# Final residual sum: eight staging buffers instead of four, the second four allocated and loaded when the phase starts

A Trainium2 kernel in raw Bass, reviewed for correctness before it was run.

## The reference

~~~python
import numpy as np
import jax
import jax.numpy as jnp
def _softmax(x, axis=-1):
    return jax.nn.softmax(x, axis=axis)
def _gelu(x):
    return jax.nn.gelu(x, approximate=True)
def _silu(x):
    return jax.nn.silu(x)
def _sigmoid(x):
    return jax.nn.sigmoid(x)
def _layernorm(x, axis=-1, eps=1e-05):
    m = jnp.mean(x, axis=axis, keepdims=True)
    v = jnp.var(x, axis=axis, keepdims=True)
    return (x - m) / jnp.sqrt(v + eps)
def _scatter_add(tgt, idx, src, axis=0):
    return tgt.at[idx].add(src)
def _segment_sum(src, seg, n):
    return jax.ops.segment_sum(src, seg, n)
kernel_name = 'mk_conv_preact_d4_conv_nchw128_r2_f963cf'
def setup_inputs(seed: int=0):
    np.random.seed(seed)
    _w = jnp.asarray
    def _rec_inputs():
        import jax
        import jax.numpy as jnp
        _gk = jax.random.key(seed)
        x = -0.000125 + 0.9999 * jax.random.normal(jax.random.fold_in(_gk, 1), (16, 64, 64, 64), jnp.float32)
        return x
    x = _rec_inputs()
    def _L0_conv_setup():
        import jax, jax.numpy as jnp
        import numpy as np
        STRIDE = 1
        PADDING = 1
        key = jax.random.key(seed)
        ks = jax.random.split(key, 5)
        B, C_in, C_out, K, KS, H, W, HID = (16, 64, 64, 4, 3, 64, 64, 32)
        return {'x': jax.random.normal(ks[0], (B, C_in, H, W), dtype=jnp.float32), 'experts': jax.random.normal(ks[1], (K, C_out, C_in, KS, KS), dtype=jnp.float32) * 0.02, 'bias': jnp.zeros((K, C_out), dtype=jnp.float32), 'w1': jax.random.normal(ks[2], (HID, C_in), dtype=jnp.float32) * 0.05, 'b1': jnp.zeros((HID,), dtype=jnp.float32), 'w2': jax.random.normal(ks[3], (K, HID), dtype=jnp.float32) * 0.05, 'b2': jnp.zeros((K,), dtype=jnp.float32)}
    _L0_conv_all = _L0_conv_setup()
    _L0_conv_in = {k: v for k, v in _L0_conv_all.items() if k in ('experts', 'bias', 'w1', 'b1', 'w2', 'b2')}
    del _L0_conv_all
    def _L1_conv_setup():
        import jax, jax.numpy as jnp
        import numpy as np
        import math
        C = 64
        KSIZE = 9
        PAD = KSIZE // 2
        def _conv1d(v, w, b):
            y = jax.lax.conv_general_dilated(v, w, window_strides=(1,), padding=[(PAD, PAD)], dimension_numbers=('NCH', 'OIH', 'NCH'))
            return y + b[None, :, None]
        def _sweep(x, w, b, axis, reverse):
            rows = jnp.moveaxis(x, axis, 0)
            if reverse:
                rows = rows[::-1]
            def step(prev, row):
                new = row + jax.nn.relu(_conv1d(prev, w, b))
                return (new, new)
            _, rest = jax.lax.scan(step, rows[0], rows[1:])
            out = jnp.concatenate([rows[:1], rest], axis=0)
            if reverse:
                out = out[::-1]
            return jnp.moveaxis(out, 0, axis)
        key = jax.random.key(seed)
        ks = jax.random.split(key, 9)
        B, H, W = (32, 36, 100)
        bound = math.sqrt(2.0 / (C * 9 * 5))
        x = jax.random.normal(ks[0], (B, C, H, W), dtype=jnp.float32)
        def wgt(k):
            return jax.random.uniform(k, (C, C, KSIZE), dtype=jnp.float32, minval=-bound, maxval=bound)
        def bia(k):
            return 0.01 * jax.random.normal(k, (C,), dtype=jnp.float32)
        return {'x': x, 'w_d': wgt(ks[1]), 'b_d': bia(ks[2]), 'w_u': wgt(ks[3]), 'b_u': bia(ks[4]), 'w_r': wgt(ks[5]), 'b_r': bia(ks[6]), 'w_l': wgt(ks[7]), 'b_l': bia(ks[8])}
    _L1_conv_all = _L1_conv_setup()
    _L1_conv_in = {k: v for k, v in _L1_conv_all.items() if k in ('w_d', 'b_d', 'w_u', 'b_u', 'w_r', 'b_r', 'w_l', 'b_l')}
    del _L1_conv_all
    def _L2_conv_setup():
        import jax, jax.numpy as jnp
        import numpy as np
        from jax import lax
        BASE = 10000.0
        def _rope(x):
            b, h, w, c = x.shape
            k_max = c // 2
            theta = 1.0 / BASE ** (jnp.arange(k_max, dtype=x.dtype) / k_max)
            angles = jnp.arange(h, dtype=x.dtype)[:, None] * theta
            cos = jnp.cos(angles)[None, None]
            sin = jnp.sin(angles)[None, None]
            xr = x.reshape(b, h, w, k_max, 2)
            re, im = (xr[..., 0], xr[..., 1])
            out = jnp.stack([re * cos - im * sin, re * sin + im * cos], axis=-1)
            return out.reshape(b, h, w, c)
        key = jax.random.key(seed)
        k1, k2, k3 = jax.random.split(key, 3)
        B, C, H, W = (8, 64, 80, 80)
        x = jax.random.normal(k1, (B, C, H, W), dtype=jnp.float32)
        qk_w = jax.random.normal(k2, (2 * C, C), dtype=jnp.float32) * 0.02
        qk_b = jnp.zeros((2 * C,), dtype=jnp.float32)
        lepe_w = jax.random.normal(k3, (C, 1, 3, 3), dtype=jnp.float32) * 0.1
        lepe_b = jnp.zeros((C,), dtype=jnp.float32)
        return {'x': x, 'qk_w': qk_w, 'qk_b': qk_b, 'lepe_w': lepe_w, 'lepe_b': lepe_b, 'num_heads': 8}
    _L2_conv_all = _L2_conv_setup()
    _L2_conv_in = {k: v for k, v in _L2_conv_all.items() if k in ('qk_w', 'qk_b', 'lepe_w', 'lepe_b')}
    del _L2_conv_all
    def _L3_conv_setup():
        import jax, jax.numpy as jnp
        import numpy as np
        import math
        C = 64
        KSIZE = 9
        PAD = KSIZE // 2
        def _conv1d(v, w, b):
            y = jax.lax.conv_general_dilated(v, w, window_strides=(1,), padding=[(PAD, PAD)], dimension_numbers=('NCH', 'OIH', 'NCH'))
            return y + b[None, :, None]
        def _sweep(x, w, b, axis, reverse):
            rows = jnp.moveaxis(x, axis, 0)
            if reverse:
                rows = rows[::-1]
            def step(prev, row):
                new = row + jax.nn.relu(_conv1d(prev, w, b))
                return (new, new)
            _, rest = jax.lax.scan(step, rows[0], rows[1:])
            out = jnp.concatenate([rows[:1], rest], axis=0)
            if reverse:
                out = out[::-1]
            return jnp.moveaxis(out, 0, axis)
        key = jax.random.key(seed)
        ks = jax.random.split(key, 9)
        B, H, W = (32, 36, 100)
        bound = math.sqrt(2.0 / (C * 9 * 5))
        x = jax.random.normal(ks[0], (B, C, H, W), dtype=jnp.float32)
        def wgt(k):
            return jax.random.uniform(k, (C, C, KSIZE), dtype=jnp.float32, minval=-bound, maxval=bound)
        def bia(k):
            return 0.01 * jax.random.normal(k, (C,), dtype=jnp.float32)
        return {'x': x, 'w_d': wgt(ks[1]), 'b_d': bia(ks[2]), 'w_u': wgt(ks[3]), 'b_u': bia(ks[4]), 'w_r': wgt(ks[5]), 'b_r': bia(ks[6]), 'w_l': wgt(ks[7]), 'b_l': bia(ks[8])}
    _L3_conv_all = _L3_conv_setup()
    _L3_conv_in = {k: v for k, v in _L3_conv_all.items() if k in ('w_d', 'b_d', 'w_u', 'b_u', 'w_r', 'b_r', 'w_l', 'b_l')}
    del _L3_conv_all
    return {'x': x, 'L0_conv_experts': _L0_conv_in['experts'], 'L0_conv_bias': _L0_conv_in['bias'], 'L0_conv_w1': _L0_conv_in['w1'], 'L0_conv_b1': _L0_conv_in['b1'], 'L0_conv_w2': _L0_conv_in['w2'], 'L0_conv_b2': _L0_conv_in['b2'], 'L1_conv_w_d': _L1_conv_in['w_d'], 'L1_conv_b_d': _L1_conv_in['b_d'], 'L1_conv_w_u': _L1_conv_in['w_u'], 'L1_conv_b_u': _L1_conv_in['b_u'], 'L1_conv_w_r': _L1_conv_in['w_r'], 'L1_conv_b_r': _L1_conv_in['b_r'], 'L1_conv_w_l': _L1_conv_in['w_l'], 'L1_conv_b_l': _L1_conv_in['b_l'], 'L2_conv_qk_w': _L2_conv_in['qk_w'], 'L2_conv_qk_b': _L2_conv_in['qk_b'], 'L2_conv_lepe_w': _L2_conv_in['lepe_w'], 'L2_conv_lepe_b': _L2_conv_in['lepe_b'], 'L3_conv_w_d': _L3_conv_in['w_d'], 'L3_conv_b_d': _L3_conv_in['b_d'], 'L3_conv_w_u': _L3_conv_in['w_u'], 'L3_conv_b_u': _L3_conv_in['b_u'], 'L3_conv_w_r': _L3_conv_in['w_r'], 'L3_conv_b_r': _L3_conv_in['b_r'], 'L3_conv_w_l': _L3_conv_in['w_l'], 'L3_conv_b_l': _L3_conv_in['b_l']}
def reference(x, L0_conv_experts, L0_conv_bias, L0_conv_w1, L0_conv_b1, L0_conv_w2, L0_conv_b2, L1_conv_w_d, L1_conv_b_d, L1_conv_w_u, L1_conv_b_u, L1_conv_w_r, L1_conv_b_r, L1_conv_w_l, L1_conv_b_l, L2_conv_qk_w, L2_conv_qk_b, L2_conv_lepe_w, L2_conv_lepe_b, L3_conv_w_d, L3_conv_b_d, L3_conv_w_u, L3_conv_b_u, L3_conv_w_r, L3_conv_b_r, L3_conv_w_l, L3_conv_b_l):
    import jax
    import jax.numpy as jnp
    def _L0_conv_ref(x, experts, bias, w1, b1, w2, b2):
        import jax, jax.numpy as jnp
        import numpy as np
        STRIDE = 1
        PADDING = 1
        g = jnp.mean(x, axis=(2, 3))
        h = jax.nn.relu(g @ w1.T + b1)
        alpha = jax.nn.softmax(h @ w2.T + b2, axis=-1)
        weff = jnp.einsum('bk,koihw->boihw', alpha, experts)
        beff = jnp.einsum('bk,ko->bo', alpha, bias)
        pad = [(PADDING, PADDING), (PADDING, PADDING)]
        def conv_one(xi, wi):
            return jax.lax.conv_general_dilated(xi[None], wi, window_strides=(STRIDE, STRIDE), padding=pad, dimension_numbers=('NCHW', 'OIHW', 'NCHW'))[0]
        out = jax.vmap(conv_one)(x, weff)
        return out + beff[:, :, None, None]
    def _L1_conv_ref(x, w_d, b_d, w_u, b_u, w_r, b_r, w_l, b_l):
        import jax, jax.numpy as jnp
        import numpy as np
        import math
        C = 64
        KSIZE = 9
        PAD = KSIZE // 2
        def _conv1d(v, w, b):
            y = jax.lax.conv_general_dilated(v, w, window_strides=(1,), padding=[(PAD, PAD)], dimension_numbers=('NCH', 'OIH', 'NCH'))
            return y + b[None, :, None]
        def _sweep(x, w, b, axis, reverse):
            rows = jnp.moveaxis(x, axis, 0)
            if reverse:
                rows = rows[::-1]
            def step(prev, row):
                new = row + jax.nn.relu(_conv1d(prev, w, b))
                return (new, new)
            _, rest = jax.lax.scan(step, rows[0], rows[1:])
            out = jnp.concatenate([rows[:1], rest], axis=0)
            if reverse:
                out = out[::-1]
            return jnp.moveaxis(out, 0, axis)
        out = _sweep(x, w_d, b_d, axis=2, reverse=False)
        out = _sweep(out, w_u, b_u, axis=2, reverse=True)
        out = _sweep(out, w_r, b_r, axis=3, reverse=False)
        out = _sweep(out, w_l, b_l, axis=3, reverse=True)
        return out
    def _L2_conv_ref(x, qk_w, qk_b, lepe_w, lepe_b, num_heads):
        import jax, jax.numpy as jnp
        import numpy as np
        from jax import lax
        BASE = 10000.0
        def _rope(x):
            b, h, w, c = x.shape
            k_max = c // 2
            theta = 1.0 / BASE ** (jnp.arange(k_max, dtype=x.dtype) / k_max)
            angles = jnp.arange(h, dtype=x.dtype)[:, None] * theta
            cos = jnp.cos(angles)[None, None]
            sin = jnp.sin(angles)[None, None]
            xr = x.reshape(b, h, w, k_max, 2)
            re, im = (xr[..., 0], xr[..., 1])
            out = jnp.stack([re * cos - im * sin, re * sin + im * cos], axis=-1)
            return out.reshape(b, h, w, c)
        b, c, H, W = x.shape
        n = H * W
        hd = c // num_heads
        xf = x.reshape(b, n, c)
        qk = (xf @ qk_w.T + qk_b).reshape(b, n, 2, c)
        q = jax.nn.elu(qk[:, :, 0]) + 1.0
        k = jax.nn.elu(qk[:, :, 1]) + 1.0
        v = xf
        q_rope = _rope(q.reshape(b, H, W, c)).reshape(b, n, num_heads, hd).transpose(0, 2, 1, 3)
        k_rope = _rope(k.reshape(b, H, W, c)).reshape(b, n, num_heads, hd).transpose(0, 2, 1, 3)
        qh = q.reshape(b, n, num_heads, hd).transpose(0, 2, 1, 3)
        kh = k.reshape(b, n, num_heads, hd).transpose(0, 2, 1, 3)
        vh = v.reshape(b, n, num_heads, hd).transpose(0, 2, 1, 3)
        z = 1.0 / (jnp.einsum('bhnd,bhd->bhn', qh, kh.mean(axis=2)) + 1e-06)
        scale = float(n) ** (-0.5)
        kv = jnp.einsum('bhnd,bhne->bhde', k_rope * scale, vh * scale)
        out = jnp.einsum('bhnd,bhde->bhne', q_rope, kv) * z[..., None]
        out = out.transpose(0, 2, 1, 3).reshape(b, n, c)
        vimg = vh.transpose(0, 2, 1, 3).reshape(b, H, W, c).transpose(0, 3, 1, 2)
        lepe = lax.conv_general_dilated(vimg, lepe_w, (1, 1), 'SAME', feature_group_count=c)
        lepe = lepe + lepe_b[None, :, None, None]
        out = out + lepe.transpose(0, 2, 3, 1).reshape(b, n, c)
        return out.transpose(0, 2, 1).reshape(b, c, H, W)
    def _L3_conv_ref(x, w_d, b_d, w_u, b_u, w_r, b_r, w_l, b_l):
        import jax, jax.numpy as jnp
        import numpy as np
        import math
        C = 64
        KSIZE = 9
        PAD = KSIZE // 2
        def _conv1d(v, w, b):
            y = jax.lax.conv_general_dilated(v, w, window_strides=(1,), padding=[(PAD, PAD)], dimension_numbers=('NCH', 'OIH', 'NCH'))
            return y + b[None, :, None]
        def _sweep(x, w, b, axis, reverse):
            rows = jnp.moveaxis(x, axis, 0)
            if reverse:
                rows = rows[::-1]
            def step(prev, row):
                new = row + jax.nn.relu(_conv1d(prev, w, b))
                return (new, new)
            _, rest = jax.lax.scan(step, rows[0], rows[1:])
            out = jnp.concatenate([rows[:1], rest], axis=0)
            if reverse:
                out = out[::-1]
            return jnp.moveaxis(out, 0, axis)
        out = _sweep(x, w_d, b_d, axis=2, reverse=False)
        out = _sweep(out, w_u, b_u, axis=2, reverse=True)
        out = _sweep(out, w_r, b_r, axis=3, reverse=False)
        out = _sweep(out, w_l, b_l, axis=3, reverse=True)
        return out
    def _gn(v, G=32, eps=1e-05):
        B_, C_, H_, W_ = v.shape
        g = v.reshape(B_, G, C_ // G, H_, W_)
        m = jnp.mean(g, axis=(2, 3, 4), keepdims=True)
        s = jnp.var(g, axis=(2, 3, 4), keepdims=True)
        return ((g - m) / jnp.sqrt(s + eps)).reshape(v.shape)
    def _ln_c(v, eps=1e-06):
        m = jnp.mean(v, axis=1, keepdims=True)
        s = jnp.var(v, axis=1, keepdims=True)
        return (v - m) / jnp.sqrt(s + eps)
    def _ln_t(v, eps=1e-05):
        m = jnp.mean(v, axis=-1, keepdims=True)
        s = jnp.var(v, axis=-1, keepdims=True)
        return (v - m) / jnp.sqrt(s + eps)
    def _to_tokens(v):
        B_, C_, H_, W_ = v.shape
        return v.reshape(B_, C_, H_ * W_).transpose(0, 2, 1)
    def _from_tokens(t, like):
        B_, C_, H_, W_ = like.shape
        return t.transpose(0, 2, 1).reshape(B_, C_, H_, W_)
    x = x + _L0_conv_ref(_gn(x), L0_conv_experts, L0_conv_bias, L0_conv_w1, L0_conv_b1, L0_conv_w2, L0_conv_b2)
    x = x + _L1_conv_ref(_gn(x), L1_conv_w_d, L1_conv_b_d, L1_conv_w_u, L1_conv_b_u, L1_conv_w_r, L1_conv_b_r, L1_conv_w_l, L1_conv_b_l)
    x = x + _L2_conv_ref(_gn(x), L2_conv_qk_w, L2_conv_qk_b, L2_conv_lepe_w, L2_conv_lepe_b, 8)
    x = x + _L3_conv_ref(_gn(x), L3_conv_w_d, L3_conv_b_d, L3_conv_w_u, L3_conv_b_u, L3_conv_w_r, L3_conv_b_r, L3_conv_w_l, L3_conv_b_l)
    return x
_drawn_inputs = setup_inputs
def setup_inputs(seed=0):
    import zlib
    import numpy as np
    out = dict(_drawn_inputs(seed))
    spreads = {'L0_conv_bias': (0.0, 0.1),
     'L0_conv_b1': (0.0, 0.8),
     'L0_conv_b2': (0.0, 0.474),
     'L2_conv_qk_b': (0.0, 2.0),
     'L2_conv_lepe_b': (0.0, 0.1)}
    factors = {'L0_conv_w1': 64.0,
     'L0_conv_w2': 8.0,
     'L1_conv_b_d': 8.0,
     'L1_conv_b_u': 8.0,
     'L1_conv_b_r': 8.0,
     'L1_conv_b_l': 8.0,
     'L2_conv_qk_w': 36.511,
     'L3_conv_b_d': 27.844,
     'L3_conv_b_u': 29.037,
     'L3_conv_b_r': 23.955,
     'L3_conv_b_l': 27.096}
    for name, (base, spread) in spreads.items():
        noise = np.random.default_rng([zlib.crc32(name.encode()), seed]).standard_normal(out[name].shape)
        drawn = base * np.exp(spread * noise) if base else spread * noise
        out[name] = jnp.asarray(drawn.astype(out[name].dtype))
    for name, factor in factors.items():
        out[name] = (out[name] * factor).astype(out[name].dtype)
    return out
~~~

## The kernel before

This version passed the check below.

Parts that the change does not touch are left out, as marked.

~~~python
from contextlib import ExitStack
import concourse.bass as bass
from concourse import mybir
P = 128
B, C, H, W = 16, 64, 64, 64
HALF = 64
J = 32
GROUPS = 32
KTAPS = 9
NBLK = 5
NB = B // 2
PADJ = 2
STEPS = 63
F32 = mybir.dt.float32
F32R = mybir.dt.float32r
I32 = mybir.dt.int32
ALU = mybir.AluOpType
ACT = mybir.ActivationFunctionType
AX_X = mybir.AxisListType.X
def semaphores(nc, ctx, tag):
    taken = []
    def sem(name):
        taken.append(nc.alloc_semaphore(name=f"{tag}_{name}"))
        return taken[-1]
    def clear():
        nc.clear_and_free_semaphores(taken)
        nc.all_engine_barrier()
    ctx.callback(clear)
    return sem
def sweep_pair(nc, ctx, S, base, w_taps, biases, tag):
    def sb(name, shape, dt=F32):
        return ctx.enter_context(nc.sbuf_tensor(f"{tag}_{name}", shape, dt))
    sem = semaphores(nc, ctx, tag)
    w_raw = sb("w_raw", [P, 2, NBLK * P])
    w_hi = sb("w_hi", [P, 2, NBLK * P], F32R)
# ... lines 36 to 41 left out
    conv = [ctx.enter_context(nc.psum_tensor(f"{tag}_conv{p}", [P, 512], F32)) for p in range(2)]
# ... lines 43 to 56 left out
    with nc.Block() as block:
# ... lines 58 to 125 left out
        def _(pe):
            pe.wait_ge(w_ready, 1)
            for k in range(2):
                with pe.Fori(0, STEPS) as i:
                    step = pe.snap(i + (k * STEPS + 1))
                    for p in range(2):
# ... lines 132 to 141 left out
                        mm.then_inc(conv_done[p], 1)
def relayout(nc, ctx, S, tag):
    sem = semaphores(nc, ctx, tag)
    moved = [sem(f"moved_{e}") for e in ("dve", "act")]
    def quarter(b, pw, ph):
# ... lines 147 to 169 left out
CH = 4
CB = J // CH
WP = W + 2
KE = 4
HID = 32
PER_LOOP = 29
XN = [4, 7, 10, 14]
PER = 4
TURNS = 3
GN_EPS = 1e-5
# ... lines 180 to 195 left out
NEWTON_STEPS = 11
# ... lines 197 to 208 left out
def dyn_conv(nc, ctx, S, x_in, x1_out, experts, bias_k, w1, b1, w2, b2, group_avg):
    def sb(name, shape, dt=F32):
        return ctx.enter_context(nc.sbuf_tensor(f"dc_{name}", shape, dt))
    sem = semaphores(nc, ctx, "dc")
    raw = [sb(f"raw{u}", [P, J, W]) for u in range(PER)]
    xn = S[:, 0, :, :].rearrange("p a b -> p (a b)").rearrange("p (u m i w) -> p u m i w", u=2, m=2, i=CB)
# ... lines 215 to 237 left out
    conv = [ctx.enter_context(nc.psum_tensor(f"dc_conv{u}", [P, 512], F32)) for u in range(2)]
    tiny = ctx.enter_context(nc.psum_tensor("dc_tiny", [P, 512], F32))
# ... lines 240 to 251 left out
    RES, INP, BOTH = slice(0, 1), slice(1, 2), slice(0, 2)
# ... lines 253 to 552 left out
HEADS, HD = 8, 8
QR = 8
PE_TAPS = [(1, 1), (0, 1), (2, 1), (0, 0)]
DVE_TAPS = [(1, 0), (1, 2), (0, 2), (2, 0), (2, 2)]
def attention(nc, ctx, S, x1, x2, x3, consts, cos_k, sin_k, cos_q, sin_q, wqk, bqk, lepe_w, lepe_b):
    def sb(name, shape, dt=F32):
        return ctx.enter_context(nc.sbuf_tensor(f"at_{name}", shape, dt))
    sem = semaphores(nc, ctx, "at")
    xr = sb("xr", [P, J, W])
    G = sb("G", [P, J, W])
    T = sb("T", [P, J + 2, C])
# ... lines 564 to 594 left out
    bank = lambda name: ctx.enter_context(nc.psum_tensor(f"at_ps_{name}", [P, 512], F32))
# ... lines 596 to 612 left out
    RES, INP = 0, 1
# ... lines 614 to 644 left out
    with nc.Block() as block:
        @block.sync
        def _(sp):
# ... lines 648 to 659 left out
            def sample(m):
# ... lines 661 to 678 left out
                for g in range(2):
                    for q in range(2):
                        dst = x3[bass.ds(m * -1 + (B - 1), 1), q * HALF:(q + 1) * HALF, :].rearrange(
                            "a p (i w) -> (a p) i w", i=J)[:, :, g * J:(g + 1) * J]
                        src = res[g * HALF:(g + 1) * HALF, :, :].rearrange("p (i q) w -> p q i w", q=2)[:, q]
# ... lines 684 to 923 left out
                nc.vector.bn_stats(bn[:, kind, q, :], x).then_inc(dve_step, 1)
                chain.count += 1
            def stats(kind):
                dve.wait_ge(dve_step, chain.offset + chain.count)
                c = slice(kind, kind + 1)
                chain.carry(pause)
                chain.step(nc.vector.bn_aggr(mv[:, kind, :], bn[:, kind, :, :]))
                chain.step(nc.vector.tensor_tensor(sq[:, c], mv[:, c, 0], mv[:, c, 0], ALU.mult))
                nc.vector.tensor_copy(me[:, c, 0], mv[:, c, 0])
                nc.vector.tensor_tensor(me[:, c, 1], sq[:, c], mv[:, c, 1], ALU.add).then_inc(me_ready[kind], 1)
            def group_var(kind, r):
                c = slice(kind, kind + 1)
                dve.wait_ge(group_done[kind], r + 1)
                chain.step(nc.vector.tensor_copy(gs[:, c, :], group_ps[:, c, :]))
                chain.step(nc.vector.tensor_tensor(sq[:, c], gs[:, c, 0], gs[:, c, 0], ALU.mult))
                chain.step(nc.vector.scalar_tensor_tensor(out=var[:, c], in0=gs[:, c, 1], scalar=GN_EPS, in1=sq[:, c],
                                                          op0=ALU.add, op1=ALU.subtract))
                rsqrt_guess(nc, chain, guess[:, c], sq[:, c], var[:, c]).then_inc(var_ready[kind], 1)
            def group_affine(kind, r):
                c = slice(kind, kind + 1)
                dve.wait_ge(rstd_ready[kind], r + 1)
                nc.vector.scalar_tensor_tensor(out=affine[:, 1, c], in0=gs[:, c, 0], scalar=-1.0,
                                               in1=affine[:, 0, c], op0=ALU.mult, op1=ALU.mult).then_inc(affine_ready[kind], 1)
            def add_x1(m):
                dve.wait_ge(x1_in, m * 16 + 16)
                nc.vector.tensor_tensor(xr[:, :, :], xr[:, :, :],
                                        S[:, bass.ds(m * -1 + (B - 1), 1), :, :].rearrange("p a w i -> p i (a w)"),
                                        ALU.add).then_inc(x2_ready, 1)
            def input_stats(m, quarters):
                if quarters[0] == 0:
                    dve.wait_ge(x2_ready, m + 1)
                for q in quarters:
                    part_stats(INP, xr[:, q * 8:(q + 1) * 8, :].rearrange("p i w -> p (i w)"), q)
            def result_stats(m, quarters):
                if quarters[0] == 0:
                    dve.wait_ge(out_added, m * 4 + 4)
                for q in quarters:
                    part_stats(RES, res[:, q * 16:(q + 1) * 16, :].rearrange("p i w -> p (i w)"), q)
            def to_slot(m):
                group_affine(RES, m)
                dve.wait_ge(affine_ready[RES], m + 1)
                for pw in range(2):
                    dst, src, scale, shift = slot_move(m, 0, pw)
                    nc.vector.tensor_scalar(dst, src, scale, shift, ALU.mult, ALU.add).then_inc(s_done, 8)
            def k_bias(m, b):
                g = m * 4 + b
                dve.wait_ge(k_done, g + 1)
                wait_from(dve, kv_done, g - 1)
                nc.vector.tensor_tensor(kt[b % 2][:, :, :], tk_ps[b % 2][:, :].rearrange("p (i j) -> p i j", i=8),
                                        bk[:, :].unsqueeze(1).to_broadcast([P, 8, W]), ALU.add).then_inc(kt_ready, 1)
            def k_finish(m, b):
                g = m * 4 + b
                k = kt[b % 2]
                dve.wait_ge(kr_ready, g + 1)
                nc.vector.scalar_tensor_tensor(out=k[:, :, :], in0=ke[b % 2][:, :, :], scalar=1.0, in1=k[:, :, :],
                                               op0=ALU.min, op1=ALU.add).then_inc(kk_ready, 1)
                dve.wait_ge(kk_ready, g + 1)
                wait_from(dve, kv_done, g - 1)
                if b == 0:
                    wait_from(dve, out_added, m * 4)
                if b == 1:
                    wait_from(dve, out_done, m * 4)
                nc.vector.tensor_tensor(pairs(kcs[b % 2][:, :, 0, :]), pairs(k[:, :, :]), table(0, b), ALU.mult).then_inc(kc_ready, 1)
            def q_elu(m, c):
                g = m * 4 + c
                q = qe[c % 2]
                dve.wait_ge(qr_ready, g + 1)
                nc.vector.scalar_tensor_tensor(out=q[:, :, :], in0=q[:, :, :], scalar=1.0, in1=qr[c % 2][:, :, :],
                                               op0=ALU.min, op1=ALU.add).then_inc(qq_ready, 1)
            def normaliser(m, c):
                dve.wait_ge(z_done, m * 4 + (c + 1))
                chain.step(nc.vector.tensor_scalar(rz[:, :, :], zt_ps, 1e-6, None, ALU.add))
                nc.vector.reciprocal(rz[:, :, :], rz[:, :, :]).then_inc(rz_ready, 1)
            def q_scale(m, c):
                g = m * 4 + c
                q = qe[c % 2]
                dve.wait_ge(zb_done, g + 1)
                nc.vector.tensor_tensor(q[:, :, :], q[:, :, :], bank_rows(zb_ps), ALU.mult).then_inc(qz_ready, 1)
                dve.wait_ge(qz_ready, g + 1)
                nc.vector.tensor_tensor(qr[c % 2][:, :, :], q[:, :, :], angle(0, c), ALU.mult).then_inc(qc_ready, 1)
            def taps(m, c, which):
                for i in which:
                    t = DVE_TAPS[i]
                    out, x = tap_views(t, c, lepe[c % 2])
                    w = lw[:, 3 * t[0] + t[1]:3 * t[0] + t[1] + 1]
                    if i == 0:
                        wait_from(dve, out_added, m * 4 + (c - 1))
                        tap = nc.vector.tensor_scalar(out, x, w, lb, ALU.mult, ALU.add)
                    else:
                        tap = nc.vector.scalar_tensor_tensor(out=out, in0=x, scalar=w, in1=out, op0=ALU.mult, op1=ALU.add)
                    if i < len(DVE_TAPS) - 1:
                        chain.step(tap)
                    else:
                        tap.then_inc(taps_done, 1)
            def lepe_sum(m, c):
                g = m * 4 + c
                dve.wait_ge(taps_done, g + 1)
                dve.wait_ge(out_done, g + 1)
                nc.vector.tensor_tensor(lepe[c % 2], lepe[c % 2], bank_rows(out_ps[c % 2]), ALU.add).then_inc(lepe_ready, 1)
            def weights(m):
                dve.wait_ge(rot_done, m + 1)
                chain.step(nc.vector.tensor_copy(ks, ks_ps))
                nc.vector.tensor_scalar(km[:, :], mask[:, 0:P:HD], ks, None, ALU.mult).then_inc(km_ready, 1)
                for i in range(2):
                    nc.vector.tensor_tensor(kvw[:, i, :].rearrange("p (g e) -> p g e", g=2),
                                            rot_ps[i].unsqueeze(1).to_broadcast([P, 2, W]),
                                            mask.rearrange("p (g e) -> p g e", g=2), ALU.mult).then_inc(kvw_ready, 1)
            def sample(m):
                k_bias(m, 0)
                if not first(m):
                    result_stats(m - 1, (0, 1))
                k_bias(m, 1)
                k_finish(m, 0)
                if not first(m):
                    result_stats(m - 1, (2, 3))
                k_finish(m, 1)
                if not first(m):
                    stats(RES)
                k_bias(m, 2)
                if not first(m):
                    group_var(RES, m - 1)
                k_finish(m, 2)
                k_bias(m, 3)
                k_finish(m, 3)
                if not last(m):
                    add_x1(m + 1)
                if not first(m):
                    to_slot(m - 1)
                dve.wait_ge(kv_done, m * 4 + 4)
                chain.step(nc.vector.tensor_copy(ks, ksp_ps))
                nc.vector.tensor_copy(ab[:, :], ab_ps[:, 0:W]).then_inc(ab_ready, 1)
                for c in range(4):
                    q_elu(m, c)
                    taps(m, c, (0, 1))
                    if c == 0 and not last(m):
                        input_stats(m + 1, (0, 1))
                    if c == 0:
                        weights(m)
                    normaliser(m, c)
                    taps(m, c, (2,))
                    if c >= 1:
                        lepe_sum(m, c - 1)
                    if c == 2 and not last(m):
                        group_var(INP, m + 1)
                    if c == 3 and not last(m):
                        group_affine(INP, m + 1)
                    taps(m, c, (3, 4))
                    q_scale(m, c)
                    if c == 1 and not last(m):
                        input_stats(m + 1, (2, 3))
                        stats(INP)
                lepe_sum(m, 3)
            nc.vector.memset(wq[:, :], 0.0).then_inc(set_up, 1)
            nc.vector.memset(wk[:, :], 0.0).then_inc(set_up, 1)
            nc.vector.memset(T[:, :, :], 0.0).then_inc(set_up, 1)
            nc.vector.memset(ones[:, :], 1.0).then_inc(set_up, 1)
            nc.vector.memset(three_halves, 1.5).then_inc(set_up, 1)
            nc.vector.memset(pause, 1.0).then_inc(set_up, 1)
            dve.wait_ge(consts_in, 16 * 16)
            for i, t in enumerate(PE_TAPS):
                w = lw[:, 3 * t[0] + t[1]:3 * t[0] + t[1] + 1]
                nc.vector.tensor_scalar(diag[:, i, :], ident, w, None, ALU.mult).then_inc(set_up, 1)
            add_x1(0)
            input_stats(0, (0, 1, 2, 3))
            stats(INP)
            group_var(INP, 0)
            group_affine(INP, 0)
            walk(dve, sample, chain, AT_LOOP)
            result_stats(B - 1, (0, 1, 2, 3))
            stats(RES)
            group_var(RES, B - 1)
            to_slot(B - 1)
AT_LOOP = 46
def attention_constants():
    import numpy as np
    p = np.arange(P)
    j, g = p % HALF, p // HALF
    avg = (j[:, None] // 2 == j[None] // 2) * 0.25
    ident = np.eye(P)
    mask = (g[:, None] == g[None]) * (j[:, None] // HD == j[None] // HD) / float(H * W)
    rot1, rot2 = np.zeros((P, P)), np.zeros((P, P))
    for d in range(W):
        for out in (d, d + HALF):
            even = d % 2 == 0
            other = d + 1 if even else d - 1
            rot1[d, out] = 1
            rot1[HALF + other, out] = -1 if even else 1
            rot2[other, out] = 1 if even else -1
            rot2[HALF + d, out] = 1
    same_j = j[:, None] == j[None]
    mats = np.stack([avg, ident, mask, rot1, rot2, same_j], 1).astype(np.float32)
    theta = (1.0 / np.float32(10000.0) ** (np.arange(W // 2, dtype=np.float32) / np.float32(W // 2))).astype(np.float32)
    angles = np.arange(H, dtype=np.float32)[:, None] * theta
    i, gg = np.arange(J) // 2, np.arange(J) % 2
    h_k = 2 * (i + 16 * gg)[None, :] + g[:, None]
    h_q = 32 * g[:, None] + np.arange(J)[None, :]
    ak = angles[h_k]
    aq = angles[h_q, (j // 2)[:, None]]
    f = lambda a: np.ascontiguousarray(a.astype(np.float32))
    return f(mats), f(np.cos(ak)), f(np.sin(ak)), f(np.cos(aq)), f(np.sin(aq))
BUFS = 4
def x3_loads(nc, x3, buf, loaded):
    with nc.Block() as block:
        @block.sync
        def _(sp):
            for n in range(BUFS):
                sp.dma_start(buf[n][:, :], x3[n]).then_inc(loaded[n], 16)
def final_sum(nc, ctx, S, x3, out, buf, loaded):
    sem = semaphores(nc, ctx, "fs")
    stored = [sem(f"stored{u}") for u in range(BUFS)]
    added = sem("added")
    def rows(u):
        return buf[u][:, :].rearrange("p (i w) -> p i w", i=J)
    def half_of(ap, n, half):
        return ap[bass.ds(n, 1)].rearrange("a c (i q) w -> (a c) q i w", q=2)[:, half]
    with nc.Block() as block:
        @block.sync
        def _(sp):
            with sp.Fori(0, B // BUFS - 1) as t:
                for u in range(BUFS):
                    sp.wait_ge(stored[u], t * 32 + 32)
                    sp.dma_start(buf[u][:, :], x3[bass.ds(t * BUFS + (u + BUFS), 1)].rearrange("a p f -> (a p) f")
                                 ).then_inc(loaded[u], 16)
        @block.scalar
        def _(act):
            with act.Fori(0, B // BUFS) as t:
                for u in range(BUFS):
                    n = t * BUFS + u
                    act.wait_ge(loaded[u], t * 16 + 16)
                    act.wait_ge(added, n + 1)
                    for half in range(2):
                        act.dma_start(half_of(out, n, half), rows(u)[half * HALF:(half + 1) * HALF, :, :]).then_inc(stored[u], 16)
            for u in range(BUFS):
                act.wait_ge(stored[u], 32 * (B // BUFS))
        @block.vector
        def _(dve):
            with dve.Fori(0, B // BUFS) as t:
                for u in range(BUFS):
                    n = t * BUFS + u
                    dve.wait_ge(loaded[u], t * 16 + 16)
                    nc.vector.tensor_tensor(rows(u), rows(u),
                                            S[:, bass.ds(n, 1), :, :].rearrange("p a w i -> p i (a w)"),
                                            ALU.add).then_inc(added, 1)
def build(nc, a, out):
    x1 = nc.dram_tensor("x1_scratch", [B, P, J * W], F32, kind="Internal").ap()
    x2 = nc.dram_tensor("x2_scratch", [B, C, H, W], F32, kind="Internal").ap()
    x3 = nc.dram_tensor("x3_scratch", [B, P, J * W], F32, kind="Internal").ap()
    with ExitStack() as whole:
        S = whole.enter_context(nc.sbuf_tensor("S", [P, B + 1, H, J], F32))
        def scnn(layer):
            for first, second, base in (("d", "u", 1), ("r", "l", 0)):
                with ExitStack() as ctx:
                    names = [f"L{layer}_conv_{{}}_{k}" for k in (first, second)]
                    sweep_pair(nc, ctx, S, base, [a[n.format("w")] for n in names], [a[n.format("b")] for n in names],
                               f"L{layer}{first}{second}")
                if base:
                    with ExitStack() as ctx:
                        relayout(nc, ctx, S, f"L{layer}re")
        with ExitStack() as ctx:
            dyn_conv(nc, ctx, S, a["x"], x1, a["L0_conv_experts"], a["L0_conv_bias"], a["L0_conv_w1"], a["L0_conv_b1"],
                     a["L0_conv_w2"], a["L0_conv_b2"], a["group_avg"])
        scnn(1)
        with ExitStack() as ctx:
            attention(nc, ctx, S, x1, x2, x3, a["matrices"], a["cos_k"], a["sin_k"], a["cos_q"], a["sin_q"],
                      a["L2_conv_qk_w"], a["L2_conv_qk_b"], a["L2_conv_lepe_w"], a["L2_conv_lepe_b"])
        buf = [whole.enter_context(nc.sbuf_tensor(f"x3_buf{u}", [P, J * W], F32)) for u in range(BUFS)]
        loaded = [nc.alloc_semaphore(name=f"x3_loaded{u}") for u in range(BUFS)]
        x3_loads(nc, x3, buf, loaded)
        scnn(3)
        with ExitStack() as ctx:
            final_sum(nc, ctx, S, x3, out, buf, loaded)
def lay_out(inputs):
    import numpy as np
    a = {k: np.asarray(v) for k, v in inputs.items()}
    a["x"] = a["x"].reshape(B, C, J, 2, W)
    a["L0_conv_experts"] = a["L0_conv_experts"].transpose(2, 0, 3, 4, 1)
    for name in ("L0_conv_bias", "L0_conv_w1", "L0_conv_w2", "L2_conv_qk_w"):
        a[name] = a[name].T
    for layer in (1, 3):
        for k in "durl":
            a[f"L{layer}_conv_w_{k}"] = a[f"L{layer}_conv_w_{k}"].transpose(1, 2, 0)
    a["L2_conv_lepe_w"] = a["L2_conv_lepe_w"].reshape(C, 9)
    a["matrices"], a["cos_k"], a["sin_k"], a["cos_q"], a["sin_q"] = attention_constants()
    a["group_avg"] = a["matrices"][:, 0, :]
    return {k: np.ascontiguousarray(v) for k, v in a.items()}
def kernel(**inputs):
    import concourse.bacc as bacc
    from concourse.bass_utils import run_bass_kernel_spmd
    nc = bacc.Bacc("TRN2", target_bir_lowering=False, num_devices=1)
    arrays = lay_out(inputs)
    aps = {k: nc.dram_tensor(k, v.shape, mybir.dt.from_np(v.dtype), kind="ExternalInput").ap() for k, v in arrays.items()}
    out = nc.dram_tensor("out", [B, C, H, W], F32, kind="ExternalOutput").ap()
    build(nc, aps, out)
    result = run_bass_kernel_spmd(nc, [arrays], core_ids=[0])
    return result.results[0]["out"]
~~~

## The change

The last phase adds the swept state in `S` to the saved `x3` and stores the output, using a rotating set of buffers. The change deepens that rotation from four to eight, so more loads and stores can be in flight at once. Four buffers are still prefetched before the last two sweep pairs. The other four start in the space the sweeps have given back, and are loaded as soon as the final phase begins.

~~~diff
--- before.py
+++ after.py
@@ -1120,17 +1120,20 @@
     ak = angles[h_k]
     aq = angles[h_q, (j // 2)[:, None]]
     f = lambda a: np.ascontiguousarray(a.astype(np.float32))
     return f(mats), f(np.cos(ak)), f(np.sin(ak)), f(np.cos(aq)), f(np.sin(aq))
-BUFS = 4
+BUFS = 8
+EARLY = 4
 def x3_loads(nc, x3, buf, loaded):
     with nc.Block() as block:
         @block.sync
         def _(sp):
-            for n in range(BUFS):
+            for n in range(EARLY):
                 sp.dma_start(buf[n][:, :], x3[n]).then_inc(loaded[n], 16)
 def final_sum(nc, ctx, S, x3, out, buf, loaded):
     sem = semaphores(nc, ctx, "fs")
+    buf = buf + [ctx.enter_context(nc.sbuf_tensor(f"fs_buf{u}", [P, J * W], F32)) for u in range(EARLY, BUFS)]
+    loaded = loaded + [sem(f"loaded{u}") for u in range(EARLY, BUFS)]
     stored = [sem(f"stored{u}") for u in range(BUFS)]
     added = sem("added")
     def rows(u):
         return buf[u][:, :].rearrange("p (i w) -> p i w", i=J)
@@ -1138,8 +1141,10 @@
         return ap[bass.ds(n, 1)].rearrange("a c (i q) w -> (a c) q i w", q=2)[:, half]
     with nc.Block() as block:
         @block.sync
         def _(sp):
+            for n in range(EARLY, BUFS):
+                sp.dma_start(buf[n][:, :], x3[n]).then_inc(loaded[n], 16)
             with sp.Fori(0, B // BUFS - 1) as t:
                 for u in range(BUFS):
                     sp.wait_ge(stored[u], t * 32 + 32)
                     sp.dma_start(buf[u][:, :], x3[bass.ds(t * BUFS + (u + BUFS), 1)].rearrange("a p f -> (a p) f")
@@ -1185,10 +1190,10 @@
         scnn(1)
         with ExitStack() as ctx:
             attention(nc, ctx, S, x1, x2, x3, a["matrices"], a["cos_k"], a["sin_k"], a["cos_q"], a["sin_q"],
                       a["L2_conv_qk_w"], a["L2_conv_qk_b"], a["L2_conv_lepe_w"], a["L2_conv_lepe_b"])
-        buf = [whole.enter_context(nc.sbuf_tensor(f"x3_buf{u}", [P, J * W], F32)) for u in range(BUFS)]
-        loaded = [nc.alloc_semaphore(name=f"x3_loaded{u}") for u in range(BUFS)]
+        buf = [whole.enter_context(nc.sbuf_tensor(f"x3_buf{u}", [P, J * W], F32)) for u in range(EARLY)]
+        loaded = [nc.alloc_semaphore(name=f"x3_loaded{u}") for u in range(EARLY)]
         x3_loads(nc, x3, buf, loaded)
         scnn(3)
         with ExitStack() as ctx:
             final_sum(nc, ctx, S, x3, out, buf, loaded)
~~~

## The check

The check is the build for the chip, then a run in the instruction-level simulator with its race detector on. The run must end, and the outputs must be finite and agree with the reference within bounds. The ways it can end:

A. it passes
B. a data race: two accesses to the same memory (SBUF, PSUM or DRAM) that nothing orders, a PSUM bank conflict among them
C. a semaphore race: a wait that different increments can meet, or an increment or clear that is not ordered with a wait and can change what the wait sees
D. deadlock or hang: instructions wait on each other for ever, whether the build finds the cycle, the simulator stops, or the run times out
E. NaN or inf turns up in an output or on the way
F. wrong values: finite, but they differ from the reference by more than the check allows
G. a read of memory that was never written or still holds another tile's data, or an access out of bounds
H. the build refuses the kernel: no space, an operand or instruction that the hardware rules do not allow, or a check of the builder such as low-precision accumulation
I. the chip stops the program with an error

## The review, before the run

**SBUF space.** This is the first risk, since the phase now holds twice the buffers.
- `S` is `[P, B + 1, H, J]` in F32: 17 × 64 × 32 × 4 = 139,264 bytes, or 136 KiB per partition.
- One buffer is 32 × 64 × 4 = 8 KiB, so eight take 64 KiB and the phase needs 200 KiB.
- The Trainium skill's page "SBUF — State Buffer" gives about 208 KiB usable per partition on trn2, so roughly 8 KiB stays free.
- The visible attention tiles point to a similar load that already builds. `S`, `xr`, `G`, `T`, `res`, the k and q tiles, the two k tables and the matrices come to about 195 KiB before `kcs`. Some of those shapes are inferred from their uses.
- During `scnn(3)` only `EARLY` = 4 buffers are live, so the sweeps see the same space as before.

**New buffers over old sweep memory.** `fs_buf4..6` overlap the memory where the last `sweep_pair` kept its weights and work tiles, and sync writes them by DMA at once.
- The order comes from the end of the sweep's `Block` and from `clear()`, which ends in `nc.all_engine_barrier()`.
- The passing version relies on the same order. `x3_loads` writes by DMA over memory that attention has just released, and attention loads over the tiles of the layer-1 sweep.
- The DVE read of `S` in `final_sum` has no semaphore of its own there, and also comes after this barrier.

**Semaphore `loaded[u]`.**
- For u < 4, `x3_loads` gives 16; for u ≥ 4, the new loop in `final_sum` gives 16. The `Fori` trip gives 16 more, for a total of 32.
- DVE and ACT wait for `t * 16 + 16`, which is 16 and then 32 over the `B // BUFS` = 2 trips.
- The second load of a buffer is issued only after its first stores finish. Two loads never share the semaphore in flight.

**Semaphore `stored[u]`.**
- Two half stores of 16 each give 32 per trip and 64 in all.
- Sync waits for 32 in its single trip. Nothing else can supply that count, because the second stores need `loaded[u]` at 32, which comes after that wait.
- ACT's last wait is `32 * (B // BUFS)` = 64, the exact total.

**Semaphore `added`.** DVE raises it once per n in order, to 16. ACT waits for n + 1 with the same `n = t * BUFS + u`.

**Buffer reuse.** The chain for buffer u is load, DVE add in place, both stores, sync's `sp.wait_ge(stored[u], t * 32 + 32)`, reload, and the second add after `loaded[u]` reaches 32. Every edge has a wait.

**Indices.** Samples 0–3 come early and 4–7 in the new loop. The `Fori` covers `t * BUFS + (u + BUFS)` = 8–15. Each of the 16 samples is loaded once, and n = 8t + u pairs it with the matching slot of `S` and `out`.

**Deadlock.** Sync issues loads 4–7 before it waits on any store, so DVE can finish its first trip without the reloads. ACT follows DVE and then frees sync. There is no cycle.

**Clearing.** `fs_loaded4..7` belong to the `fs` group and are cleared at its end. Both DVE and ACT have waited for 32, and ACT for 64 on each `stored`, so no increment is outstanding. Names do not collide, and 13 `fs` semaphores plus four kept ones are below the 256 on the core, of which some are reserved. The numbers reused from the sweep were cleared before its barrier.

**Closures.** `buf = buf + [...]` and `loaded = loaded + [...]` rebind locals before `rows` and the engine bodies run, so every body sees eight entries. `x3_loads` uses only the first four.

**Uninitialised reads and numerics.** Each buffer is filled whole before DVE reads it. The arithmetic is the same F32 add.

**Least trusted place.** `sp.Fori(0, B // BUFS - 1)` is now `Fori(0, 1)`, a loop of one trip. Its expressions stay valid at t = 0, whether t is a register or folds to a constant. The 200 KiB footprint comes next.

Chances: A 93%, B 2%, C 1%, D 1%, E 0.3%, F 0.7%, G 0.5%, H 1.3%, I 0.2%.

Forecast: A.

## The result

The version passed the check.

## Which parts matter

Each of these was run through the same check:

- the change without its part at lines 1133 to 1133 (from `stored = [sem(f"stored{u}") for u in range(BUFS)]`) of the kernel before: was refused by the build ("IndexError: list index out of range /   line 1219, in kernel: build(nc, aps, out) /   line 1197, in build: final_sum(nc, ctx, S, x3, out, buf, loaded)")
- the change without its part at lines 1142 to 1142 (from `with sp.Fori(0, B // BUFS - 1) as t:`) of the kernel before: deadlocked ("DeadlockException: Deadlock detected! / simulate(): machine quiescent with 5 timeline(s) still parked — deadlock: /   core 0 I-6524: parked on SemWait { wait: SyncWait { sync_type: semaphore, id: 112, ant_name: Some("fs_stored4"), wait_mode: sem_ge_imm, wait_value: Some(32), wait_reg: None }, receive_overhead_ns: 0 }")
- the change without its part at lines 1189 to 1190 (from `buf = [whole.enter_context(nc.sbuf_tensor(f"x3_buf{u}", [P, J * W], F3`) of the kernel before: was refused by the build ("AssertionError: ran out of SBUF while allocating tensor L3du_w_hi (dt.float32r[128, 2, 640]); need 5120B, have 2912B (base=226432, top=229344) /   line 1197, in build: scnn(3) /   line 1182, in scnn: sweep_pair(nc, ctx, S, base, [a[n.format("w")] for n in names], [a[n.format("b")] for n in names],")

## Why

The change does three things that need each other: it makes the rotation eight deep, it allocates and loads the second four buffers inside `final_sum`, and it keeps only four alive through `scnn(3)`. Three runs each left out one part, and each failed in a different way.

**Space.** With all eight buffers allocated before `scnn(3)`, the build stopped at `L3du_w_hi`: "need 5120B, have 2912B (base=226432, top=229344)".
- By then the code has allocated `S` (139,264 bytes), eight buffers (65,536) and `w_raw` (5,120), which is 209,920 in all. The printed base is 16,512 higher, so allocation appears to start at about that offset. This is inferred from the numbers.
- With `range(EARLY)` the same point lies 32,768 bytes lower, and the sweep builds.
- In `final_sum` the sweep's tensors are gone. `S` and eight buffers end at about 16,512 + 204,800 = 221,312, which leaves about 8,032 bytes. A ninth 8,192-byte buffer would not fit by this count (not run).

**List lengths.** `x3_loads` and the caller now hold four entries, while the `for u in range(BUFS)` loops in `final_sum` run over eight. The lines `buf = buf + [...]` and `loaded = loaded + [...]` close that gap before any engine body indexes the lists. Without them the build gave "IndexError: list index out of range" in `final_sum`.

**First fill of buffers 4 to 7.** In sync's code order, `sp.wait_ge(stored[u], t * 32 + 32)` stands before the reload that raises `loaded[u]`.
- For u = 4, `stored[4]` is raised by ACT's stores, which stand after `act.wait_ge(loaded[u], t * 16 + 16)`. `loaded[4]` therefore needs a first increment from outside the `Fori`.
- The new loop `for n in range(EARLY, BUFS)` supplies it, ahead of the `Fori`.
- Without that loop, sync passes u = 0 to 3, which `x3_loads` had filled, and parks at u = 4. The tool names "fs_stored4" with wait value 32. That value is sync's, because ACT's closing wait is `32 * (B // BUFS)` = 64. ACT and DVE need `loaded[4]`, whose only remaining increment comes from the reload behind sync's wait.

**Counts.** With B = 16 and BUFS = 8, DVE and ACT make two trips and sync makes one.
- Each `loaded[u]` goes to 16 from its first load and to 32 from the reload.
- Each `stored[u]` gets two increments of 16 per trip, 64 in all.
- `added` ends at 16.
- The reload index `t * BUFS + (u + BUFS)` covers 8 to 15 at t = 0. With the two prefetch loops, every sample is loaded once.

**Reuse.** The reload waits for both stores of that buffer, and the second add waits for the reload. The new tensors begin where the sweep's released tensors lay. The visible ordering there is `nc.all_engine_barrier()` in `clear()`, which runs as the sweep's `ExitStack` closes. The full version passed with the race detector on.

**Not settled.** No run removed the barrier or the store wait, so their necessity is read from the code. Sync's reload loop was run at this depth only as the single-trip `Fori(0, 1)`, not as a longer one. Nothing shows whether eight buffers are faster than four.

## On a chip

Nothing shown is a run on a chip, so both correctness there and any gain in time are open. The Trainium skill's page "DMA: Bandwidth & Descriptors" says that only the full 16 means the data has landed, and every load and store wait here counts in whole sixteens; it also says that all DMAs share the same 16 engines, so a deeper rotation need not raise throughput.

## The review in hindsight

The review was right, and the deciding steps match the runs. "Sync issues loads 4–7 before it waits on any store" is the point on which the deadlocked variant turns. "`buf = buf + [...]` and `loaded = loaded + [...]` rebind locals before `rows` and the engine bodies run" is the point on which the IndexError turns. "During `scnn(3)` only `EARLY` = 4 buffers are live, so the sweeps see the same space as before" is the point on which the SBUF refusal turns.

Its estimate that "roughly 8 KiB stays free" agrees with the 8,032 bytes that follow from the printed base and top.

One support was weaker than it needed to be. The tally of attention tiles at about 195 KiB rests in part on shapes inferred from their uses, as the review says, and the 200 KiB against 208 KiB comparison already carried the argument.

## What to carry to other kernels

When a buffer rotation is made deeper and the loop's first trip already waits for a slot's earlier use, check that every slot gets its first fill from code that stands before that loop; here, without that fill, the run deadlocked at slot 4's first reuse wait. Check that each list indexed by the new depth has that many entries in every function that indexes it to that depth. Add up SBUF separately for every phase in which the buffers are live: eight buffers fit in the last phase here, but not beside the sweep's weights.
